# A change to a kernel

A Trainium2 kernel in raw Bass. Each change is traced through the code before it is run; then its result is given, and at the end why.

## The inputs

From the reference program:

~~~python
kernel_name = 'mk_adj_resnorm_d1_adj_r2_546442'
_drawn_inputs = setup_inputs
def setup_inputs(seed: int=0):
    np.random.seed(seed)
    _w = jnp.asarray
    def _rec_inputs():
        import jax
        import jax.numpy as jnp
        _gk = jax.random.key(seed)
        x = 7.22e-05 + 1 * jax.random.normal(jax.random.fold_in(_gk, 1), (16, 512, 256), jnp.float32)
        _w = (1.0 + jnp.arange(512, dtype=jnp.float32)) ** (-0.5)
        _w = _w / _w.mean()
        _pij = jnp.clip(0.0078125 * _w[:, None] * _w[None, :], 0.0, 1.0)
        _a = jax.random.uniform(jax.random.fold_in(_gk, 2), (512, 512)) < _pij
        _a = jnp.logical_or(_a, jnp.swapaxes(_a, -1, -2))
        _a = jnp.logical_or(_a, jnp.eye(512, dtype=bool))
        _af = _a.astype(jnp.float32)
        _af = _af * jax.random.uniform(jax.random.fold_in(_gk, 3), (512, 512), jnp.float32, 0.05, 0.00390622)
        adj = _af
        return (x, adj)
    x, adj = _rec_inputs()
    def _L0_gnn_setup():
        import jax, jax.numpy as jnp
        import numpy as np
        B, N, D, T = (64, 128, 256, 3)
        def _lin(v, W, b):
            return jnp.einsum('...i,oi->...o', v, W) + b
        key = jax.random.key(seed)
        ks = jax.random.split(key, 12)
        s2 = 1.0 / np.sqrt(2 * D)
        s1 = 1.0 / np.sqrt(D)
        return {'x': jax.random.normal(ks[0], (B, N, D), jnp.float32), 'in_mat': jax.random.uniform(ks[1], (N, N), jnp.float32) / N, 'out_mat': jax.random.uniform(ks[2], (N, N), jnp.float32) / N, 'w3_w': jax.random.normal(ks[3], (D, 2 * D), jnp.float32) * s2, 'w3_b': jnp.zeros((D,), jnp.float32), 'u3_w': jax.random.normal(ks[4], (D, D), jnp.float32) * s1, 'u3_b': jnp.zeros((D,), jnp.float32), 'w4_w': jax.random.normal(ks[5], (D, 2 * D), jnp.float32) * s2, 'w4_b': jnp.zeros((D,), jnp.float32), 'w5_w': jax.random.normal(ks[6], (D, 2 * D), jnp.float32) * s2, 'w5_b': jnp.zeros((D,), jnp.float32), 'u5_w': jax.random.normal(ks[7], (D, D), jnp.float32) * s1, 'u5_b': jnp.zeros((D,), jnp.float32)}
    _L0_gnn_all = _L0_gnn_setup()
    _L0_gnn_in = {k: v for k, v in _L0_gnn_all.items() if k in ('w3_w', 'w3_b', 'u3_w', 'u3_b', 'w4_w', 'w4_b', 'w5_w', 'w5_b', 'u5_w', 'u5_b')}
    del _L0_gnn_all
    return {'x': x, 'adj': adj, 'L0_gnn_w3_w': _L0_gnn_in['w3_w'], 'L0_gnn_w3_b': _L0_gnn_in['w3_b'], 'L0_gnn_u3_w': _L0_gnn_in['u3_w'], 'L0_gnn_u3_b': _L0_gnn_in['u3_b'], 'L0_gnn_w4_w': _L0_gnn_in['w4_w'], 'L0_gnn_w4_b': _L0_gnn_in['w4_b'], 'L0_gnn_w5_w': _L0_gnn_in['w5_w'], 'L0_gnn_w5_b': _L0_gnn_in['w5_b'], 'L0_gnn_u5_w': _L0_gnn_in['u5_w'], 'L0_gnn_u5_b': _L0_gnn_in['u5_b']}
def setup_inputs(seed=0):
    import zlib
    import numpy as np
    out = dict(_drawn_inputs(seed))
    spreads = {'L0_gnn_w3_b': (0.0, 0.46),
     'L0_gnn_u3_b': (0.0, 0.406),
     'L0_gnn_w4_b': (0.0, 0.8),
     'L0_gnn_w5_b': (0.0, 0.1),
     'L0_gnn_u5_b': (0.0, 0.1)}
    factors = {'L0_gnn_w3_w': 2.889, 'L0_gnn_w4_w': 7.03}
    for name, (base, spread) in spreads.items():
        noise = np.random.default_rng([zlib.crc32(name.encode()), seed]).standard_normal(out[name].shape)
        drawn = base * np.exp(spread * noise) if base else spread * noise
        out[name] = jnp.asarray(drawn.astype(out[name].dtype))
    for name, factor in factors.items():
        out[name] = (out[name] * factor).astype(out[name].dtype)
    return out
~~~

## The kernel

This version passes the check below. Parts that the changes do not touch are left out, as marked.

~~~python
from contextlib import ExitStack
import concourse.bass as bass
from concourse import mybir
P = 128
F32 = mybir.dt.float32
F32R = mybir.dt.float32r
ALU = mybir.AluOpType
ACT = mybir.ActivationFunctionType
STEPS = 3
EPS = 1e-5
WARM_PRODUCTS = 9
def gated_graph_resnorm(nc, B, N, D, x, x_t, adj_t, u3_t, w4_t, w3_t, w5_t, u5_t, biases, out):
    C = N // P
    K = D // P
    PAIRS = B // 2
    UNITS = 2 * STEPS
    Q = P // 32
    E = 32
    QF = C * D // Q
    assert N == 512 and K == 2 and C * D == K * N
    with ExitStack() as ctx:
        def sb(name, shape, dt=F32):
            return ctx.enter_context(nc.sbuf_tensor(name, shape, dt))
        def sem(name):
            return ctx.enter_context(nc.semaphore(name))
        ps_agg = ctx.enter_context(nc.psum_tensor("ps_agg", [P, K, N], F32))
        ps_r = ctx.enter_context(nc.psum_tensor("ps_r", [P, K, N], F32))
        ps_z = ctx.enter_context(nc.psum_tensor("ps_z", [P, K, N], F32))
        ps_v = ctx.enter_context(nc.psum_tensor("ps_v", [P, K, N], F32))
        ps_turned = [t[:, k, 0:D] for t in (ps_agg, ps_z) for k in range(K)]
        assert len(ps_turned) == C
        x_all = sb("x_all", [P, B, C * D])
        xt = sb("xt", [P, 2, K, N])
        adj_raw = x_all[:, B - 2:B, :].rearrange("p b f -> p (b f)").rearrange("p (c n) -> p c n", n=N)
        names = ["u3", "w4", "w3", "w5", "u5"]
        halves = {"u3": 1, "w4": 2, "w3": 2, "w5": 2, "u5": 1}
        w_dram = {"u3": u3_t, "w4": w4_t, "w3": w3_t, "w5": w5_t, "u5": u5_t}
        w_raw = {w: x_all[:, B - 3 - n, 0:halves[w] * K * D].rearrange("p (a k d) -> p a k d", k=K, d=D)
                 for n, w in enumerate(names)}
        bias_raw = sb("bias_raw", [P, 5, K])
        bias = sb("bias", [P, 3, K])
        identity = sb("identity", [P, P])
        adj_head, adj_rest = sb("adj_head", [P, C, N], F32R), sb("adj_rest", [P, C, N], F32R)
        w_head = {w: sb(f"{w}_head", [P, K, D], F32R) for w in names}
        w_rest = {w: sb(f"{w}_rest", [P, K, D], F32R) for w in names}
        hn_head, hn_rest = (sb(n, [P, 2, C, D], F32R) for n in ("hn_head", "hn_rest"))
        ht_head, ht_rest = (sb(n, [P, 2, K, N], F32R) for n in ("ht_head", "ht_rest"))
        a_head, a_rest = (sb(n, [P, K, N], F32R) for n in ("a_head", "a_rest"))
        rh_head, rh_rest = (sb(n, [P, K, N], F32R) for n in ("rh_head", "rh_rest"))
        ht = sb("ht", [P, 2, K, N])
        h_blocks = sb("h_blocks", [P, Q, K * C * E])
        hn = sb("hn", [P, Q, QF])
        u3h = sb("u3h", [P, K, N])
        r = sb("r", [P, K, N])
        rh = sb("rh", [P, K, N])
        z = sb("z", [P, K, N])
        v = sb("v", [P, K, N])
        stats = sb("stats", [P, 2, C, 6])
        mean_var = sb("mean_var", [P, 2, C, 2])
        var_eps = sb("var_eps", [P, 2, C])
        eps = sb("eps", [P, C])
        minus_half = sb("minus_half", [P, C])
        rstd = sb("rstd", [P, 2, C])
# ... lines 64 to 66 left out
        xt_landed = [sem("xt_even_landed"), sem("xt_odd_landed")]
        adj_landed = [sem(f"adj{c}_landed") for c in range(C)]
        w_landed = {w: sem(f"{w}_landed") for w in names}
        bias_landed = sem("bias_landed")
        out_stored = sem("out_stored")
# ... lines 72 to 75 left out
        turned = sem("turned")
# ... lines 77 to 89 left out
        z_done = sem("z_done")
        v_done = sem("v_done")
        a_head_ready = sem("a_head_ready")
        a_rest_ready = sem("a_rest_ready")
        u3_copied = sem("u3_copied")
        r_ready = sem("r_ready")
        rh_ready = sem("rh_ready")
        rh_head_ready = sem("rh_head_ready")
        rh_rest_ready = sem("rh_rest_ready")
        z_summed = sem("z_summed")
        z_ready = sem("z_ready")
        v_ready = sem("v_ready")
        v_minus_h = sem("v_minus_h")
        v_times_z = sem("v_times_z")
        h_ready = sem("h_ready")
        blocks_ready = sem("blocks_ready")
        hn_moved = sem("hn_moved")
        y_ready = sem("y_ready")
        stats_ready = sem("stats_ready")
        moments_ready = sem("moments_ready")
# ... lines 110 to 117 stand in the diff
            def load_x(pair, parity):
                sp.dma_start(x_all[:, bass.ds(2 * pair + parity, 1), :],
                             x[bass.ds(2 * pair + parity, 1), :, :].rearrange("b p f -> p b f"),
                             ).then_inc(x_landed[parity], 16)
            def load_xt(pair, parity):
                sp.dma_start(xt[:, parity, :, :],
                             xt_dram[bass.ds(2 * pair + parity, 1), :, :, :].rearrange("b p k n -> p (b k) n"),
                             ).then_inc(xt_landed[parity], 16)
            def store(pair, parity):
                sp.wait_ge(out_ready, 2 * pair + parity + 1)
                sp.dma_start(out[bass.ds(2 * pair + parity, 1), :, :].rearrange("b p f -> p b f"),
                             x_all[:, bass.ds(2 * pair + parity, 1), :],
                             ).then_inc(out_stored, 16)
            def load_next(pair):
                for parity in range(2):
                    sp.wait_ge(x_landed[parity], 16 * (pair + 1))
                    load_x(pair + 1, parity)
                    sp.wait_ge(h_ready, 2 * (UNITS * pair + parity + 1))
                    load_xt(pair + 1, parity)
            for c in range(C):
                sp.dma_start(adj_raw[:, c, :], adj_dram[:, c, :]).then_inc(adj_landed[c], 16)
                if c == 0:
                    load_x(0, 0)
            load_xt(0, 0)
            for w in names:
                sp.dma_start(w_raw[w].rearrange("p a k d -> p (a k d)"), w_dram[w]
                             ).then_inc(w_landed[w], 16)
                if w == "u3":
                    sp.dma_start(bias_raw[:, :, :].rearrange("p b k -> p (b k)"), biases
                                 ).then_inc(bias_landed, 16)
            load_x(0, 1)
            load_xt(0, 1)
            load_next(0)
            with sp.Fori(1, PAIRS - 1) as pair:
# ... lines 152 to 161 stand in the diff
            nc.gpsimd.memset(minus_half[:, :], -0.5).then_inc(constants_set, 1)
            nc.gpsimd.memset(eps[:, :], EPS).then_inc(constants_set, 1)
            pool.wait_ge(constants_set, 3)
            nc.gpsimd.affine_select(out=identity[:, :], in_=identity[:, :], compare_op=ALU.not_equal,
                                    fill=1.0, base=0, pattern=[[-1, P]], channel_multiplier=1
                                    ).then_inc(identity_ready, 1)
            def inverse_deviation(graph, parity):
                pool.wait_ge(moments_ready, graph + 1)
                nc.gpsimd.tensor_tensor(var_eps[:, parity, :], mean_var[:, parity, :, 1], eps[:, :], ALU.add
                                        ).then_inc(eps_added, 1)
# ... lines 172 to 180 stand in the diff
                nc.tensor.matmul(acc, lhs_head, rhs_head, start=first, stop=False, skip_group_check=joins)
                nc.tensor.matmul(acc, lhs_head, rhs_rest, start=False, stop=False, skip_group_check=joins)
                return nc.tensor.matmul(acc, lhs_rest, rhs_head, start=False, stop=last, skip_group_check=joins)
            def aggregate(parity, k, c, state, adjacency):
# ... lines 185 to 195 stand in the diff
                setup = very_first = first_pair and k_unit == 0
                pe.wait_ge(hn_head_ready, u + 1)
                if setup:
                    for c in range(C):
                        pe.wait_ge(adj_head_ready, c + 1)
                        for k in range(K):
                            aggregate(parity, k, c, hn_head, adj_head)
                        pe.wait_ge(adj_rest_ready, c + 1)
                        for k in range(K):
                            aggregate(parity, k, c, hn_head, adj_rest)
                for k in range(K):
                    if not setup:
                        for c in range(C):
                            aggregate(parity, k, c, hn_head, adj_head)
                            aggregate(parity, k, c, hn_head, adj_rest)
                    if k == 0:
                        pe.wait_ge(hn_rest_ready, u + 1)
                    for c in range(C):
                        last = aggregate(parity, k, c, hn_rest, adj_head)
                    last.then_inc(agg_done, 1)
                pe.wait_ge(ht_head_ready, u + 1)
                pe.wait_ge(ht_rest_ready, u + 1)
                if setup:
                    pe.wait_ge(w_head_ready, 1)
                    pe.wait_ge(w_rest_ready, 1)
                else:
                    pe.wait_ge(r_ready, 2 * u)
                for o in range(K):
                    for k in range(K):
# ... lines 225 to 230 stand in the diff
                for o in range(K):
                    pe.wait_ge(u3_copied, 2 * u + o + 1)
                    for k in range(K):
                        if o == 0:
                            pe.wait_ge(a_head_ready, 2 * u + k + 1)
                            pe.wait_ge(a_rest_ready, 2 * u + k + 1)
                        last = weigh("w4", ps_r, a_head, a_rest, k, o, last=k == K - 1, joins=True)
                    last.then_inc(r_done, 1)
# ... lines 239 to 250 stand in the diff
                else:
# ... lines 252 to 258 stand in the diff
                for o in range(K):
                    for k in range(K):
                        if o == 0:
                            pe.wait_ge(rh_head_ready, 2 * u + k + 1)
                            pe.wait_ge(rh_rest_ready, 2 * u + k + 1)
                        last = weigh("u5", ps_v, rh_head, rh_rest, k, o, last=k == K - 1)
                    last.then_inc(v_done, 1)
            pe.wait_ge(warm_ready, 1)
            for _ in range(WARM_PRODUCTS):
# ... lines 268 to 283 stand in the diff
                n = names.index(w)
                if halves[w] == 2:
                    act.wait_ge(w_summed, n)
                else:
                    act.wait_ge(w_landed[w], 16)
                nc.scalar.copy(w_head[w][:, :, :], w_raw[w][:, 0, :, :]).then_inc(w_head_ready, 1)
            def candidate(u):
                for o in range(K):
                    act.wait_ge(v_done, 2 * u - 1 + o)
                    nc.scalar.activation(v[:, o, :], ps_v[:, o, :], ACT.Tanh, bias=bias[:, 2, o:o + 1]
                                         ).then_inc(v_ready, 1)
            def aggregation_head(u, k):
                act.wait_ge(agg_done, 2 * u + k + 1)
                nc.scalar.copy(a_head[:, k, :], ps_agg[:, k, :]).then_inc(a_head_ready, 1)
            def split_x_t(pair, parity):
                act.wait_ge(xt_landed[parity], 16 * (pair + 1))
                nc.scalar.copy(ht_head[:, parity, :, :], xt[:, parity, :, :]).then_inc(ht_head_ready, 1)
            def move(n, count):
                for m in range(n, n + count):
                    q, j = m // Q, m % Q
# ... lines 304 to 309 stand in the diff
                very_first = isinstance(i, int) and i == 0 and k_unit == 0
                ended = k_unit in (0, UNITS - 1)
                following = not (last_pair and k_unit == UNITS - 1)
                pair = i if k_unit == 0 else i + 1
                if not very_first:
                    candidate(u)
                aggregation_head(u, 0)
                if not ended:
                    act.wait_ge(h_ready, 2 * u)
                    nc.scalar.copy(ht_head[:, other, :, :], ht[:, other, :, :]).then_inc(ht_head_ready, 1)
# ... lines 320 to 333 stand in the diff
                    act.wait_ge(r_done, 2 * u + o + 1)
                    nc.scalar.activation(r[:, o, :], ps_r[:, o, :], ACT.Sigmoid, bias=bias[:, 1, o:o + 1]
# ... lines 336 to 356 stand in the diff
                act.wait_ge(adj_landed[c], 16)
                nc.scalar.copy(adj_head[:, c, :], adj_raw[:, c, :]).then_inc(adj_head_ready, 1)
            split_x_t(0, 0)
            weight_head("u3")
            weight_head("w4")
            act.wait_ge(bias_ready, 3)
            for k_unit in range(UNITS):
                unit(0, k_unit)
            with act.Fori(1, PAIRS - 1) as i:
                for k_unit in range(UNITS):
# ... lines 367 to 373 stand in the diff
                return nc.vector.tensor_tensor(out_, whole, head.bitcast(F32), ALU.subtract)
            def aggregation_rest(u, k):
                dve.wait_ge(a_head_ready, 2 * u + k + 1)
                rest(a_rest[:, k, :], ps_agg[:, k, :], a_head[:, k, :]).then_inc(a_rest_ready, 1)
            def split_x_t(pair, parity):
                dve.wait_ge(ht_head_ready, UNITS * pair + parity + 1)
                rest(ht_rest[:, parity, :, :], xt[:, parity, :, :], ht_head[:, parity, :, :]
                     ).then_inc(ht_rest_ready, 1)
            def by_chunk(t, parity):
                return t[:, parity, :, :].rearrange("p c (f e) -> p f c e", e=E)
            def nodes_head(whole, parity):
                nc.vector.tensor_scalar(by_chunk(hn_head, parity), whole, 1.0, None, ALU.mult
                                        ).then_inc(hn_head_ready, 1)
            def nodes_rest(whole, parity, n):
                dve.wait_ge(hn_head_ready, n)
                rest(by_chunk(hn_rest, parity), whole, by_chunk(hn_head, parity)).then_inc(hn_rest_ready, 1)
            def as_rows(whole):
                return whole.rearrange("p (f c e) -> p f c e", c=C, e=E)
            def x_head(pair, parity):
                dve.wait_ge(x_landed[parity], 16 * (pair + 1))
                nodes_head(as_rows(rows(pair, parity)), parity)
            def x_rest(pair, parity):
                nodes_rest(as_rows(rows(pair, parity)), parity, UNITS * pair + parity + 1)
            def split_hn(u, parity):
                whole = as_rows(hn[:, :, :].rearrange("p q f -> p (q f)"))
                dve.wait_ge(hn_moved, u)
                nodes_head(whole, parity)
                nodes_rest(whole, parity, u + 2)
            def adjacency_rest(c):
                dve.wait_ge(adj_head_ready, c + 1)
                rest(adj_rest[:, c, :], adj_raw[:, c, :], adj_head[:, c, :]).then_inc(adj_rest_ready, 1)
            def weight_sum(w):
                dve.wait_ge(w_landed[w], 16)
                nc.vector.tensor_tensor(w_raw[w][:, 0, :, :], w_raw[w][:, 0, :, :], w_raw[w][:, 1, :, :],
                                        ALU.add).then_inc(w_summed, 1)
            def weight_rest(w):
                n = names.index(w)
                dve.wait_ge(w_head_ready, n + 1)
                rest(w_rest[w][:, :, :], w_raw[w][:, 0, :, :], w_head[w][:, :, :]).then_inc(w_rest_ready, 1)
            def less_state(u, o, h):
                dve.wait_ge(v_ready, 2 * u - 1 + o)
                nc.vector.tensor_tensor(v[:, o, :], v[:, o, :], h[:, o, :], ALU.subtract).then_inc(v_minus_h, 1)
            def times_z(u, o):
                dve.wait_ge(v_minus_h, 2 * u - 1 + o)
                dve.wait_ge(z_ready, 2 * u - 1 + o)
                nc.vector.tensor_tensor(v[:, o, :], v[:, o, :], z[:, o, :], ALU.mult).then_inc(v_times_z, 1)
            def plus_state(u, o, h, parity):
                dve.wait_ge(v_times_z, 2 * u - 1 + o)
                nc.vector.tensor_tensor(ht[:, parity, o, :], v[:, o, :], h[:, o, :], ALU.add).then_inc(h_ready, 1)
            def new_state(u, h, parity):
                less_state(u, 0, h)
                times_z(u, 0)
                less_state(u, 1, h)
                plus_state(u, 0, h, parity)
                times_z(u, 1)
                plus_state(u, 1, h, parity)
            def transpose_blocks(u, parity):
                dve.wait_ge(h_ready, 2 * u)
                nc.vector.transpose(h_blocks[:, :, :].rearrange("p j (f e) -> p j f e", e=E),
                                    ht[:, parity, :, :].rearrange("p k n -> p (k n)")
                                    .rearrange("p (f j i) -> p j f i", j=Q, i=E)).then_inc(blocks_ready, 1)
            def rows(pair, parity):
                return x_all[:, bass.ds(2 * pair + parity, 1), :].rearrange("p b f -> p (b f)")
            def chunk(y, c):
# ... lines 438 to 444 stand in the diff
                for c in range(C):
                    last = nc.vector.bn_stats(stats[:, parity, c, :], chunk(y, c))
                last.then_inc(stats_ready, 1)
            def moments(parity):
                for c in range(C):
                    last = nc.vector.bn_aggr(mean_var[:, parity, c, :], stats[:, parity, c, :])
                last.then_inc(moments_ready, 1)
            def normalise(pair, parity):
                y = rows(pair, parity)
                dve.wait_ge(rstd_ready, 2 * pair + parity + 1)
                for c in range(C):
                    last = nc.vector.tensor_scalar(chunk(y, c), chunk(y, c), mean_var[:, parity, c, 0:1],
                                                   rstd[:, parity, c:c + 1], ALU.subtract, ALU.mult)
# ... lines 458 to 463 stand in the diff
                first_pair = isinstance(i, int) and i == 0
                very_first = first_pair and k_unit == 0
                ended = k_unit in (0, UNITS - 1)
                following = not (last_pair and k_unit == UNITS - 1)
                pair = i if k_unit == 0 else i + 1
                h_before = state((k_unit - 1) % UNITS)
                normed = k_unit < 2 and not first_pair
                if not very_first:
                    new_state(u, h_before, other)
                aggregation_rest(u, 0)
                if not very_first:
                    transpose_blocks(u, other)
                if normed:
                    dve.wait_ge(y_ready, 2 * i - 1 + k_unit)
                aggregation_rest(u, 1)
                if normed:
                    statistics(i - 1, parity)
                    dve.wait_ge(stats_ready, 2 * i - 1 + k_unit)
                if not ended:
                    dve.wait_ge(ht_head_ready, u + 2)
                    rest(ht_rest[:, other, :, :], ht[:, other, :, :], ht_head[:, other, :, :]
                         ).then_inc(ht_rest_ready, 1)
                elif following and not very_first:
                    split_x_t(pair, other)
                if very_first:
                    weight_sum("w3")
                    weight_rest("w3")
                    weight_sum("w5")
                if normed:
                    moments(parity)
                if ended and following and not very_first:
# ... lines 495 to 500 stand in the diff
                    if very_first and k == 0:
                        weight_rest("w5")
                for k in range(K):
                    dve.wait_ge(rh_head_ready, 2 * u + k + 1)
                    rest(rh_rest[:, k, :], rh[:, k, :], rh_head[:, k, :]).then_inc(rh_rest_ready, 1)
                if very_first:
                    weight_rest("u5")
                if normed:
                    normalise(i - 1, parity)
                dve.wait_ge(z_done, u + 1)
                dve.wait_ge(u3_copied, 2 * u + 2)
                nc.vector.tensor_tensor(z[:, :, :], ps_z[:, :, :], u3h[:, :, :], ALU.add).then_inc(z_summed, 1)
                if not ended:
                    split_hn(u, other)
                elif very_first:
# ... lines 516 to 518 left out
                else:
                    residual(u, i if k_unit else i - 1, other)
            nc.vector.memset(zero[:, :], 0.0).then_inc(zero_ready, 1)
            nc.vector.memset(a_head[:, 0, :].bitcast(mybir.dt.uint32), 0).then_inc(warm_ready, 1)
            adjacency_rest(0)
            x_head(0, 0)
            for c in range(1, C):
                adjacency_rest(c)
            x_rest(0, 0)
            split_x_t(0, 0)
            dve.wait_ge(bias_landed, 16)
            for n, (b, c) in enumerate(((0, 1), (2, 1), (3, 4))):
                nc.vector.tensor_tensor(bias[:, n, :], bias_raw[:, b, :], bias_raw[:, c, :], ALU.add
                                        ).then_inc(bias_ready, 1)
            weight_rest("u3")
            weight_sum("w4")
            weight_rest("w4")
            for k_unit in range(UNITS):
                unit(0, k_unit)
            with dve.Fori(1, PAIRS - 1) as i:
                for k_unit in range(UNITS):
# ... lines 540 to 563 stand in the diff
    import concourse.bacc as bacc
    from concourse.bass_utils import run_bass_kernel_spmd
    B, N, D = x.shape
    C, K, Q, E = N // P, D // P, P // 32, 32
    x, adj = np.asarray(x), np.asarray(adj)
    def weights(w):
        w = np.asarray(w)
        return np.ascontiguousarray(w.T.reshape(-1, P, D).transpose(1, 0, 2).reshape(P, -1))
    def aggregation_weights(w):
        w = np.asarray(w)
        return weights(w.reshape(D, -1, K, Q, E).transpose(0, 1, 3, 2, 4).reshape(D, -1))
    arrays = {
        "x": np.ascontiguousarray(x.reshape(B, P, C, K, Q, E).transpose(0, 1, 4, 3, 2, 5).reshape(B, P, -1)),
        "x_t": np.ascontiguousarray(x.reshape(B, P, C, D).transpose(0, 3, 2, 1).reshape(B, D, N)),
        "adj_t": np.ascontiguousarray(adj.reshape(P, C, N).transpose(2, 1, 0).reshape(N, N)),
        "u3_t": weights(L0_gnn_u3_w),
        "w4_t": aggregation_weights(L0_gnn_w4_w),
        "w3_t": aggregation_weights(L0_gnn_w3_w),
        "w5_t": aggregation_weights(L0_gnn_w5_w),
        "u5_t": weights(L0_gnn_u5_w),
        "biases": np.ascontiguousarray(
            np.stack([np.asarray(b) for b in (L0_gnn_w3_b, L0_gnn_u3_b, L0_gnn_w4_b, L0_gnn_w5_b, L0_gnn_u5_b)])
            .reshape(5, D // P, P).transpose(2, 0, 1).reshape(P, -1)),
    }
    nc = bacc.Bacc("TRN2", target_bir_lowering=False, num_devices=1)
    args = [nc.dram_tensor(f"in_{n}", a.shape, F32, kind="ExternalInput").ap() for n, a in arrays.items()]
# ... lines 590 to 594 stand in the diff
~~~

## The check

Each version is built for the chip and then run in the instruction-level simulator with its race detector on. The run must end, and the outputs must be finite and agree with the reference within bounds. A version can fail by a data race, a semaphore race, a deadlock, NaN or inf, wrong values, a read of memory that it has not written, or a refusal by the build. The simulator fills memory that was never written with NaN and refuses most reads of bytes that still belong to an earlier tile. The race detector takes semaphore waits and drains, with what follows from them, as order. Queue order serves between TensorE's matmuls and transposes, except in the row-tile case below; on another engine it does not order a compute instruction's write after an earlier compute instruction's read, whatever the distance. It also counts as data races, when nothing orders them, two engines on one PSUM bank and 32-partition quadrant, reads included; two matmuls from different row tiles of one tiling mode into one bank and quadrant; and two Pool instructions in which different Q7 cores both read or both write the same 16 partitions, the cores being counted from each operand's start partition. A wait on an engine's compute instruction covers its earlier compute instructions. Most reads of SBUF or PSUM bytes last written under another tensor's name are refused, padding included.

## Change 1, to the kernel above

~~~diff
--- before.py
+++ after.py
@@ -110,8 +110,23 @@
         eps_added = sem("eps_added")
         rstd_ready = sem("rstd_ready")
         out_ready = sem("out_ready")
+        blocks_moved = sem("blocks_moved")
+        last_sum_ready = sem("last_sum_ready")
+        zh_ready = sem("zh_ready")
+        kept_ready = sem("kept_ready")
+        vz_ready = sem("vz_ready")
+        last_y_ready = sem("last_y_ready")
+        last_eps_added = sem("last_eps_added")
+        last_rstd_ready = sem("last_rstd_ready")
         xt_dram = x_t.rearrange("b (k p) n -> b p k n", p=P)
         adj_dram = adj_t.rearrange("(p c) n -> p c n", c=C)
+        LAST = UNITS * PAIRS - 1
+        HALVES = 2
+        HN = N // HALVES
+        CH = C // HALVES
+        def half_cols(half):
+            return slice(half * HN, (half + 1) * HN)
+        kept = xt[:, 0, :, :]
         block = ctx.enter_context(nc.Block())
         @block.sync
         def _(sp):
@@ -152,10 +167,18 @@
                 store(pair - 1, 0)
                 store(pair - 1, 1)
                 load_next(pair)
-            for pair in (PAIRS - 2, PAIRS - 1):
-                store(pair, 0)
-                store(pair, 1)
-            sp.wait_ge(out_stored, 16 * B)
+            store(PAIRS - 2, 0)
+            store(PAIRS - 2, 1)
+            sp.wait_ge(blocks_ready, LAST)
+            for q in range(Q):
+                sp.dma_start(hn[:, q, :].rearrange("(j e) f -> e j f", j=Q), h_blocks[E * q:E * (q + 1), :, :]
+                             ).then_inc(blocks_moved, 16)
+            store(PAIRS - 1, 0)
+            for half in range(HALVES):
+                part = slice(half * CH * D, (half + 1) * CH * D)
+                sp.wait_ge(out_ready, B + half)
+                sp.dma_start(out[B - 1, :, part], x_all[:, B - 1, part]).then_inc(out_stored, 16)
+            sp.wait_ge(out_stored, 16 * (B - 1 + HALVES))
         @block.gpsimd
         def _(pool):
             nc.gpsimd.memset(identity[:, :], 0.0).then_inc(constants_set, 1)
@@ -172,9 +195,25 @@
                 pool.wait_ge(eps_added, graph + 1)
                 nc.gpsimd.tensor_tensor(rstd[:, parity, :], var_eps[:, parity, :], minus_half[:, :], ALU.pow
                                         ).then_inc(rstd_ready, 1)
-            with pool.Fori(0, PAIRS) as pair:
+            with pool.Fori(0, PAIRS - 1) as pair:
                 inverse_deviation(2 * pair, 0)
                 inverse_deviation(2 * pair + 1, 1)
+            pool.wait_ge(xt_landed[1], 16 * PAIRS)
+            pool.wait_ge(h_ready, 2 * (LAST - 1))
+            for k in range(K):
+                nc.gpsimd.tensor_tensor(kept[:, k, :], xt[:, 1, k, :], ht[:, 1, k, :], ALU.add).then_inc(last_sum_ready, 1)
+            for k in range(K):
+                pool.wait_ge(z_ready, 2 * LAST + k + 1)
+                nc.gpsimd.tensor_tensor(u3h[:, k, :], z[:, k, :], ht[:, 1, k, :], ALU.mult).then_inc(zh_ready, 1)
+                pool.wait_ge(last_sum_ready, k + 1)
+                pool.wait_ge(zh_ready, k + 1)
+                nc.gpsimd.tensor_tensor(kept[:, k, :], kept[:, k, :], u3h[:, k, :], ALU.subtract).then_inc(kept_ready, 1)
+            inverse_deviation(B - 2, 0)
+            for half in range(HALVES):
+                part = slice(half * CH, (half + 1) * CH)
+                pool.wait_ge(last_eps_added, half + 1)
+                nc.gpsimd.tensor_tensor(rstd[:, 1, part], var_eps[:, 1, part], minus_half[:, part], ALU.pow
+                                        ).then_inc(last_rstd_ready, 1)
         @block.tensor
         def _(pe):
             def product(acc, lhs_head, lhs_rest, rhs_head, rhs_rest, first, last=False, joins=False):
@@ -185,11 +224,33 @@
                 return nc.tensor.matmul(ps_agg[:, k, :], state[:, parity, c, k * P:(k + 1) * P], adjacency[:, c, :],
                                         start=c == 0 and state is hn_head and adjacency is adj_head,
                                         stop=c == C - 1 and state is hn_rest)
-            def weigh(w, acc, head, rest, k, o, first=False, last=False, joins=False):
+            def weigh(w, acc, head, rest, k, o, first=False, last=False, joins=False, nodes=slice(0, N)):
                 cols = slice(o * P, (o + 1) * P)
-                return product(acc[:, o, :], w_head[w][:, k, cols], w_rest[w][:, k, cols],
-                               head[:, k, :], rest[:, k, :], first, last, joins)
-            def unit(i, k_unit):
+                return product(acc[:, o, nodes], w_head[w][:, k, cols], w_rest[w][:, k, cols],
+                               head[:, k, nodes], rest[:, k, nodes], first, last, joins)
+            def update_gate(u):
+                if not (isinstance(u, int) and u == 0):
+                    pe.wait_ge(z_summed, u)
+                for o in range(K):
+                    for k in range(K):
+                        if o == 0:
+                            pe.wait_ge(a_head_ready, 2 * u + k + 1)
+                            pe.wait_ge(a_rest_ready, 2 * u + k + 1)
+                        last = weigh("w3", ps_z, a_head, a_rest, k, o, first=k == 0, last=k == K - 1)
+                    if u == LAST or o == K - 1:
+                        last.then_inc(z_done, 1)
+            def last_candidate(u):
+                for half in range(HALVES):
+                    for k in range(K):
+                        if half == 0:
+                            pe.wait_ge(rh_head_ready, 2 * u + k + 1)
+                            pe.wait_ge(rh_rest_ready, 2 * u + k + 1)
+                        for o in range(K):
+                            last = weigh("u5", ps_v, rh_head, rh_rest, k, o, last=k == K - 1, joins=True,
+                                         nodes=half_cols(half))
+                            if k == K - 1:
+                                last.then_inc(v_done, 1)
+            def unit(i, k_unit, final=False):
                 u = UNITS * i + k_unit
                 parity = k_unit % 2
                 first_pair = isinstance(i, int) and i == 0
@@ -225,6 +286,8 @@
                         last = weigh("u3", ps_r, ht_head[:, parity], ht_rest[:, parity], k, o,
                                      first=k == 0, last=k == K - 1)
                     last.then_inc(u3_done, 1)
+                if final:
+                    update_gate(u)
                 if setup:
                     pe.wait_ge(w_head_ready, 2)
                     pe.wait_ge(w_rest_ready, 2)
@@ -239,12 +302,8 @@
                 if setup:
                     pe.wait_ge(w_head_ready, 3)
                     pe.wait_ge(w_rest_ready, 3)
-                else:
-                    pe.wait_ge(z_summed, u)
-                for o in range(K):
-                    for k in range(K):
-                        last = weigh("w3", ps_z, a_head, a_rest, k, o, first=k == 0, last=k == K - 1)
-                last.then_inc(z_done, 1)
+                if not final:
+                    update_gate(u)
                 if setup:
                     pe.wait_ge(w_head_ready, 4)
                     pe.wait_ge(w_rest_ready, 4)
@@ -252,7 +311,10 @@
                     pe.wait_ge(v_ready, 2 * u)
                 for o in range(K):
                     for k in range(K):
-                        weigh("w5", ps_v, a_head, a_rest, k, o, first=k == 0)
+                        weigh("w5", ps_v, a_head, a_rest, k, o, first=k == 0, joins=final)
+                if final:
+                    last_candidate(u)
+                    return
                 if setup:
                     pe.wait_ge(w_head_ready, 5)
                     pe.wait_ge(w_rest_ready, 5)
@@ -268,16 +330,18 @@
                 nc.tensor.matmul(ps_v[:, 0, :], a_head[:, 0, 0:P], a_head[:, 0, :], start=True, stop=True)
             for k_unit in range(UNITS):
                 unit(0, k_unit)
-            with pe.Fori(1, PAIRS) as i:
+            with pe.Fori(1, PAIRS - 1) as i:
                 for k_unit in range(UNITS):
                     unit(i, k_unit)
+            for k_unit in range(UNITS):
+                unit(PAIRS - 1, k_unit, final=k_unit == UNITS - 1)
             pe.wait_ge(identity_ready, 1)
-            pe.wait_ge(h_ready, 2 * UNITS * PAIRS)
             for c in range(C):
                 for k in range(K):
-                    last = nc.tensor.transpose(ps_turned[c][:, k * P:(k + 1) * P], ht[:, 1, k, c * P:(c + 1) * P],
-                                               identity[:, :])
-                last.then_inc(turned, 1)
+                    if c % CH == 0:
+                        pe.wait_ge(last_y_ready, K * (c // CH) + k + 1)
+                    nc.tensor.transpose(ps_turned[c][:, k * P:(k + 1) * P], v[:, k, c * P:(c + 1) * P],
+                                        identity[:, :]).then_inc(turned, 1)
         @block.scalar
         def _(act):
             def weight_head(w):
@@ -304,6 +368,12 @@
                     last = nc.scalar.copy(hn[E * j:E * (j + 1), q, :], h_blocks[E * q:E * (q + 1), j, :])
                 if n + count == Q * Q:
                     last.then_inc(hn_moved, 1)
+            def gate(u, parts):
+                for o in range(K):
+                    if o < parts:
+                        act.wait_ge(z_summed, u + o + 1)
+                    nc.scalar.activation(z[:, o, :], z[:, o, :], ACT.Sigmoid, bias=bias[:, 0, o:o + 1]
+                                         ).then_inc(z_ready, 1)
             def unit(i, k_unit, last_pair=False):
                 u = UNITS * i + k_unit
                 other = 1 - k_unit % 2
@@ -320,14 +390,17 @@
                 elif following and not very_first:
                     split_x_t(pair, other)
                 aggregation_head(u, 1)
-                if not very_first:
+                final = last_pair and k_unit == UNITS - 1
+                if not very_first and not final:
                     act.wait_ge(blocks_ready, u)
                     move(0, 2)
                 for o in range(K):
                     act.wait_ge(u3_done, 2 * u + o + 1)
                     nc.scalar.copy(u3h[:, o, :], ps_r[:, o, :]).then_inc(u3_copied, 1)
-                    if not very_first:
+                    if not very_first and not final:
                         move(2 + 3 * o, 3)
+                if final:
+                    gate(u, 2)
                 if very_first:
                     weight_head("w3")
                 for o in range(K):
@@ -336,21 +409,20 @@
                                          ).then_inc(r_ready, 1)
                     if very_first and o == 0:
                         weight_head("w5")
-                    elif o == 0:
+                    elif o == 0 and not final:
                         move(8, 2)
                 for k in range(K):
                     act.wait_ge(rh_ready, 2 * u + k + 1)
                     nc.scalar.copy(rh_head[:, k, :], rh[:, k, :]).then_inc(rh_head_ready, 1)
                 if very_first:
                     weight_head("u5")
+                if final:
+                    return
                 if not very_first:
                     move(10, 6)
                 else:
                     split_x_t(pair, other)
-                act.wait_ge(z_summed, u + 1)
-                for o in range(K):
-                    nc.scalar.activation(z[:, o, :], z[:, o, :], ACT.Sigmoid, bias=bias[:, 0, o:o + 1]
-                                         ).then_inc(z_ready, 1)
+                gate(u, 1)
             act.wait_ge(zero_ready, 1)
             nc.scalar.activation(table_use[:, :], zero[:, :], ACT.Sigmoid)
             for c in range(C):
@@ -367,7 +439,11 @@
                     unit(i, k_unit)
             for k_unit in range(UNITS):
                 unit(PAIRS - 1, k_unit, last_pair=True)
-            candidate(UNITS * PAIRS)
+            for half in range(HALVES):
+                for o in range(K):
+                    act.wait_ge(v_done, 2 * LAST + K * half + o + 1)
+                    nc.scalar.activation(v[:, o, half_cols(half)], ps_v[:, o, half_cols(half)], ACT.Tanh,
+                                         bias=bias[:, 2, o:o + 1]).then_inc(v_ready, 1)
         @block.vector
         def _(dve):
             def rest(out_, whole, head):
@@ -438,7 +514,10 @@
                 return y.rearrange("p (f c e) -> p f c e", c=C, e=E)[:, :, c, :]
             def residual(u, pair, parity):
                 y = rows(pair, parity)
-                dve.wait_ge(hn_moved, u)
+                if isinstance(u, int) and u == LAST:
+                    dve.wait_ge(blocks_moved, 16 * Q)
+                else:
+                    dve.wait_ge(hn_moved, u)
                 nc.vector.tensor_tensor(y, hn[:, :, :].rearrange("p q f -> p (q f)"), y, ALU.add).then_inc(y_ready, 1)
             def statistics(pair, parity):
                 y = rows(pair, parity)
@@ -458,6 +537,66 @@
                 last.then_inc(out_ready, 1)
             def state(k_unit):
                 return xt[:, k_unit % 2, :, :] if k_unit < 2 else ht[:, k_unit % 2, :, :]
+            def gate_sum(u, o):
+                dve.wait_ge(z_done, u + o + 1)
+                dve.wait_ge(u3_copied, 2 * u + o + 1)
+                nc.vector.tensor_tensor(z[:, o, :], ps_z[:, o, :], u3h[:, o, :], ALU.add).then_inc(z_summed, 1)
+            def reset_state(u, k, h):
+                dve.wait_ge(r_ready, 2 * u + k + 1)
+                nc.vector.tensor_tensor(rh[:, k, :], r[:, k, :], h[:, k, :], ALU.mult).then_inc(rh_ready, 1)
+            def reset_rest(u, k):
+                dve.wait_ge(rh_head_ready, 2 * u + k + 1)
+                rest(rh_rest[:, k, :], rh[:, k, :], rh_head[:, k, :]).then_inc(rh_rest_ready, 1)
+            def finish(u, h):
+                gate_sum(u, 0)
+                residual(u, PAIRS - 1, 0)
+                gate_sum(u, 1)
+                dve.wait_ge(y_ready, B - 1)
+                statistics(PAIRS - 1, 0)
+                reset_state(u, 0, h)
+                dve.wait_ge(stats_ready, B - 1)
+                moments(0)
+                reset_state(u, 1, h)
+                reset_rest(u, 0)
+                reset_rest(u, 1)
+                normalise(PAIRS - 1, 0)
+                for half in range(HALVES):
+                    last_state(half)
+                for half in range(HALVES):
+                    last_moments(half)
+                for half in range(HALVES):
+                    last_normalise(half)
+            def last_state(half):
+                cols = half_cols(half)
+                for k in range(K):
+                    dve.wait_ge(v_ready, 2 * LAST + K * half + k + 1)
+                    nc.vector.tensor_tensor(v[:, k, cols], v[:, k, cols], z[:, k, cols], ALU.mult).then_inc(vz_ready, 1)
+                for k in range(K):
+                    if half == 0:
+                        dve.wait_ge(kept_ready, k + 1)
+                    dve.wait_ge(vz_ready, K * half + k + 1)
+                    nc.vector.tensor_tensor(v[:, k, cols], v[:, k, cols], kept[:, k, cols], ALU.add
+                                            ).then_inc(last_y_ready, 1)
+            def last_moments(half):
+                part = slice(half * CH, (half + 1) * CH)
+                for c in range(half * CH, (half + 1) * CH):
+                    dve.wait_ge(turned, K * (c + 1))
+                    last = nc.vector.bn_stats(stats[:, 1, c, :], ps_turned[c])
+                last.then_inc(stats_ready, 1)
+                dve.wait_ge(stats_ready, B - 1 + half + 1)
+                for c in range(half * CH, (half + 1) * CH):
+                    last = nc.vector.bn_aggr(mean_var[:, 1, c, :], stats[:, 1, c, :])
+                last.then_inc(moments_ready, 1)
+                dve.wait_ge(moments_ready, B - 1 + half + 1)
+                nc.vector.tensor_scalar(var_eps[:, 1, part], mean_var[:, 1, part, 1], EPS, None, ALU.add
+                                        ).then_inc(last_eps_added, 1)
+            def last_normalise(half):
+                dve.wait_ge(last_rstd_ready, half + 1)
+                for c in range(half * CH, (half + 1) * CH):
+                    last = nc.vector.tensor_scalar(x_all[:, B - 1, c * D:(c + 1) * D], ps_turned[c],
+                                                   mean_var[:, 1, c, 0:1], rstd[:, 1, c:c + 1],
+                                                   ALU.subtract, ALU.mult)
+                last.then_inc(out_ready, 1)
             def unit(i, k_unit, last_pair=False):
                 u = UNITS * i + k_unit
                 parity, other = k_unit % 2, 1 - k_unit % 2
@@ -495,6 +634,9 @@
                     x_head(pair, other)
                     x_rest(pair, other)
                 h = state(k_unit)
+                if last_pair and k_unit == UNITS - 1:
+                    finish(u, h)
+                    return
                 for k in range(K):
                     dve.wait_ge(r_ready, 2 * u + k + 1)
                     nc.vector.tensor_tensor(rh[:, k, :], r[:, k, :], h[:, k, :], ALU.mult).then_inc(rh_ready, 1)
@@ -540,24 +682,6 @@
                     unit(i, k_unit)
             for k_unit in range(UNITS):
                 unit(PAIRS - 1, k_unit, last_pair=True)
-            units = UNITS * PAIRS
-            dve.wait_ge(y_ready, B - 1)
-            statistics(PAIRS - 1, 0)
-            new_state(units, state(UNITS - 1), 1)
-            dve.wait_ge(stats_ready, B - 1)
-            moments(0)
-            y = rows(PAIRS - 1, 1)
-            for c in range(C):
-                dve.wait_ge(turned, c + 1)
-                by_quadrant = [t.rearrange(how, q=Q, k=K) for t, how in (
-                    (ps_turned[c], "p (k q e) -> p q k e"), (chunk(y, c), "p (q k) e -> p q k e"))]
-                nc.vector.tensor_tensor(by_quadrant[1], by_quadrant[0], by_quadrant[1], ALU.add).then_inc(y_ready, 1)
-            dve.wait_ge(y_ready, B - 1 + C)
-            statistics(PAIRS - 1, 1)
-            dve.wait_ge(stats_ready, B)
-            moments(1)
-            normalise(PAIRS - 1, 0)
-            normalise(PAIRS - 1, 1)
 def kernel(x, adj, L0_gnn_w3_w, L0_gnn_w3_b, L0_gnn_u3_w, L0_gnn_u3_b, L0_gnn_w4_w, L0_gnn_w4_b,
            L0_gnn_w5_w, L0_gnn_w5_b, L0_gnn_u5_w, L0_gnn_u5_b):
     import numpy as np
@@ -590,5 +714,6 @@
     args.append(nc.dram_tensor("out", (B, P, C * D), F32, kind="ExternalOutput").ap())
     gated_graph_resnorm(nc, B, N, D, *args)
     result = run_bass_kernel_spmd(nc, [{f"in_{n}": a for n, a in arrays.items()}], core_ids=[0])
-    out = result.results[0]["out"].reshape(B, P, Q, K, C, E)
-    return np.ascontiguousarray(out.transpose(0, 1, 4, 3, 2, 5).reshape(B, N, D))
+    raw = result.results[0]["out"]
+    out = raw.reshape(B, P, Q, K, C, E).transpose(0, 1, 4, 3, 2, 5).reshape(B, N, D)
+    return np.ascontiguousarray(np.concatenate([out[:B - 1], raw[B - 1:].reshape(1, N, D)]))
~~~

### Trace

1. The hunks, in diff order.
 - Semaphores and names: eight new semaphores, `LAST = 95` and `B = 16`, so correctly `PAIRS = 8`, `UNITS = 6`, `LAST = 47`. `HALVES = 2`, `HN = 256`, `CH = 2`. `kept` aliases `xt[:, 0]`.
 - SP: four `h_blocks` to `hn` DMAs, and the last graph stored in two parts.
 - Pool: loop shortened to seven pairs; `kept`, `u3h` products, and `last_rstd_ready`.
 - PE: `update_gate`, `last_candidate`, `final`, transposes of `v`.
 - ACT: `gate`, moves skipped in the final unit, Tanh by halves of `ps_v`.
 - DVE: `residual` wait, `finish`, `last_state`, `last_moments`, `last_normalise`; the old tail is removed.
 - Host: graph 15 is taken in raw order.

2. The value 95 set down in step 1 is wrong: 6*8 - 1 = 47, and 47 is used below.

3. SP movement. `sp.wait_ge(blocks_ready, LAST)` waits for 47. Unit 0 makes no transpose and units 1 to 47 make one each, so 47 is the one that holds the final even graph. Its producer is a DVE instruction queued after the last `split_hn`, so earlier reads of `hn` are covered. Four DMAs add 64 to `blocks_moved` and `residual` waits for `16 * Q` = 64, the full sum, so a partial count cannot pass it.

4. The destination of these DMAs is `hn[:, q, :].rearrange("(j e) f -> e j f", j=Q)`. Its dim 0 is e, and j in dim 1 steps 32 partitions. The Trainium skill's DMA page says that such an SBUF-side pattern builds and runs but mis-addresses, since the partition comes from dim 0 alone. The row of `hn` is 4 KiB, so on that reading j = 1 lands 128 KiB along the same partition. Whether the simulator reads the pattern flat or this way does not show in the code. This stays open as a possible fault.

5. Gate counts. Before unit 47, `z_summed` and `z_done` hold 47. `update_gate(47)` waits `z_summed` 47, then raises `z_done` to 48 and 49. `gate_sum(u, 0)` waits 48 and `gate_sum(u, 1)` waits 49. ACT waits `z_summed` 48 and 49, and `z_ready` goes from 94 to 95 and 96. Pool waits `2 * LAST + k + 1` = 95, 96. While DVE reads bank 0 of `ps_z`, PE writes bank 1, a different bank. The counts agree.

6. Could Pool overwrite `u3h` or `xt[:, 0]` too early? `u3h[:, k]` is written after `z_ready` 95+k, which follows the `gate_sum` that reads it. `kept` is written after `h_ready` 92, from `new_state` in unit 46, while `xt[:, 0]` as state is last read in unit 43. The head and rest splits of it are earlier still: the wait in unit 46's chain on candidate results puts them behind. `xt[:, 1]` still holds graph 15, and `h_ready` 92 is the write of `ht[:, 1]`. Pool's SBUF operands are legal.

7. Algebra: `kept` = x + h - zh, and `last_state` gives vz + kept, which equals h + z(v - h) + x. That is the required sum.

8. PE `last_candidate`. For half 0: k = 0 writes o = 0 and 1; k = 1 writes o = 0 and raises `v_done` from 94 to 95, then o = 1 raises it to 96. Half 1 begins at once with k = 0, o = 0: `weigh("u5", ps_v, ..., nodes=half_cols(1))` writes `ps_v[:, 0, 256:512]`. The waits at the head of `last_candidate` stand under `if half == 0`, so half 1 has none.

9. ACT's tail: `act.wait_ge(v_done, 2 * LAST + K * half + o + 1)` is 95 for half 0, o = 0. Then Tanh reads `ps_v[:, 0, 0:256]`. Are these different banks? `ps_v` is `[P, K, N]` F32, so `ps_v[:, 0, :]` is 512 * 4 = 2048 bytes, exactly one bank. The four PSUM tensors take 4 KiB each and fill the 16 KiB, so each o is one bank and both halves of o share it, on all four quadrants.

10. Does anything order the half-0 Tanh against half 1's matmuls? PE issues half 1 with no wait on `v_ready`. ACT's wait of 95 orders only the matmuls up to the first increment; the half-1 products into bank 0 come after it. No wait in either direction covers the pair. The same holds for o = 1, with 96 against half 1's o = 1 products. The Trainium skill's PSUM page says that a TensorE write and a ScalarE read in one bank and quadrant collide even at disjoint columns. The detector counts this as a data race. The path is straight code and needs no special timing.

11. Remaining places. Accumulation: `w5` starts the group over all 512 columns with `first=k == 0`, and the half products use `start=False`, so the has_written bits are set and the sums are right. The last halves raise `v_done` to 97 and 98, which ACT awaits.

12. Transposes: PE waits `last_y_ready` 1, 2 for c = 0 and 3, 4 for c = 2. They go to four separate banks, `ps_agg` 0 and 1 and `ps_z` 0 and 1. DVE waits `turned` 2, 4, 6, 8, so a bank is read only when both its transposes are finished. `gate_sum` reads of `ps_z` precede `last_y_ready` on DVE.

13. Tail counts: `stats_ready` and `moments_ready` reach 15, 16, 17; Pool's `inverse_deviation(14, 0)` waits 15. `out_ready` reaches 15, 16, 17, and SP waits 15, 16, 17. `out_stored` ends at 16 * 17, matching `B - 1 + HALVES` = 17. No cycle is seen: DVE's `normalise` needs Pool, which needs `z_ready` 96, which needs `gate_sum` 1 issued earlier on DVE. The raw order `c*D + d` matches the host's reshape to N, D for graph 15.

14. Weighing. The certain fault is the unordered PE write and ACT read in each `ps_v` bank. The possible one is the partition step in the `hn` DMA, which is met earlier if the simulator addresses it from dim 0 alone, and could then show as a bad access or wrong values. The forecast is a data race, a PSUM bank conflict on `ps_v`.

Verdict before the run: it fails with a data race (chance of passing: 4 in 100).

### Result

The version was refused by the build.

~~~text
AssertionError: Cannot rearrange SBTensorHandle or PSumTensorHandle across different partitions
  line 715, in kernel: gated_graph_resnorm(nc, B, N, D, *args)
  line 131, in gated_graph_resnorm: @block.sync
  line 174, in _: sp.dma_start(hn[:, q, :].rearrange("(j e) f -> e j f", j=Q), h_blocks[E * q:E * (q + 1), :, :]
~~~

## Trying a fix

Step 4 doubted this pattern; the build refuses it at line 174, `hn[:, q, :].rearrange("(j e) f -> e j f", j=Q)`, as rearranging across partitions. Each j block needs its own DMA, so `blocks_moved` must reach 16 * 16 = 256. Step 10's race also needs a PE wait.

~~~diff
--- before.py
+++ after.py
@@ -172,6 +172,7 @@
             sp.wait_ge(blocks_ready, LAST)
             for q in range(Q):
-                sp.dma_start(hn[:, q, :].rearrange("(j e) f -> e j f", j=Q), h_blocks[E * q:E * (q + 1), :, :]
-                             ).then_inc(blocks_moved, 16)
+                for j in range(Q):
+                    sp.dma_start(hn[E * j:E * (j + 1), q, :], h_blocks[E * q:E * (q + 1), j, :]
+                                 ).then_inc(blocks_moved, 16)
             store(PAIRS - 1, 0)
             for half in range(HALVES):
@@ -238,8 +239,9 @@
                             pe.wait_ge(a_rest_ready, 2 * u + k + 1)
                         last = weigh("w3", ps_z, a_head, a_rest, k, o, first=k == 0, last=k == K - 1)
-                    if u == LAST or o == K - 1:
+                    if (isinstance(u, int) and u == LAST) or o == K - 1:
                         last.then_inc(z_done, 1)
             def last_candidate(u):
                 for half in range(HALVES):
+                    pe.wait_ge(v_ready, 2 * u + K * half)
                     for k in range(K):
                         if half == 0:
@@ -516,5 +518,5 @@
                 y = rows(pair, parity)
                 if isinstance(u, int) and u == LAST:
-                    dve.wait_ge(blocks_moved, 16 * Q)
+                    dve.wait_ge(blocks_moved, 16 * Q * Q)
                 else:
                     dve.wait_ge(hn_moved, u)
~~~

Each DMA now joins two plain 32-partition slices, the same pairs that `move` copies, and `residual` awaits all 256 increments. The build hid the `ps_v` race: PE now awaits `v_ready` 96 before half 1, and ACT reaches 96 from half 0 alone, so no cycle arises. The `isinstance` guard keeps a loop's symbolic `u` out of the comparison with `LAST`. The remaining risk is another build refusal or an ordering gap in the new tail; a pass is likely. Chance of passing: 77 in 100.

The patched version passed the check.

The pass confirms the plain slices and the count of 256, and the patch cures the refused view for the check; it was not run on a chip. No run tested the `v_ready` wait or the `isinstance` guard alone, so "The build hid the `ps_v` race" is read from code. The wait gives up overlap of half 1's `u5` products with the half-0 Tanh; its pass at half 0, for 94, repeats an earlier wait.

## Why change 1 failed

The rule that decides is the builder's, known from the message: a `rearrange` of an SBTensorHandle or PSumTensorHandle may not split the partition dim and move part of it to a later dim. The Trainium skill's DMA page says that such a pattern builds and runs but mis-addresses; this builder refuses it, so the two differ. Before the change, `move` reached other partitions only by plain dim-0 ranges on ScalarE.

On a chip. The build refuses this version, so no program exists and nothing reaches a chip.

The trace in hindsight. Step 4 reached the place and left it open: "Whether the simulator reads the pattern flat or this way does not show in the code." It took from the DMA page that the pattern builds, and never asked whether the builder would refuse it. Step 14 then ranked it as a bad access or wrong values, behind the PSUM conflict, and its forecast of a data race was wrong. A build refusal comes before any simulated event. The printed code showed the contrast: the other printed on-chip `rearrange` calls keep `p` whole and in front, and `move` slices `E * j:E * (j + 1)`.

The collision of steps 8 to 10 was never reached, so no run shows it. By the code it is likely real: half 1's products enter the `ps_v` banks that the half-0 Tanh reads, with no wait between. The patched version orders the two by `pe.wait_ge(v_ready, 2 * u + K * half)`, which is 96 before half 1. Step 1's `LAST = 95` was already corrected to 47 in step 2.

To carry over. For any `rearrange` of an SBTensorHandle or PSumTensorHandle in raw Bass, for instance when per-block copies are folded into one DMA, check whether it splits dim 0 and moves part of it to a later dim; this builder refuses that, and the refusal ranks ahead of any race found in simulation.
